# A change to a kernel

A Trainium2 kernel in Tile. Each change is traced through the code before it is run; then its result is given, and at the end why.

## The inputs

The reference program's inputs, by name, type and shape:

~~~text
x: float32 [4, 96, 64, 64]
L0_conv_ln_g: float32 [2, 96]
L0_conv_ln_b: float32 [2, 96]
L0_conv_in_w: float32 [2, 96, 384]
L0_conv_conv_w: float32 [2, 192, 4]
L0_conv_conv_b: float32 [2, 192]
L0_conv_xproj_w: float32 [2, 192, 38]
L0_conv_dt_w: float32 [2, 6, 192]
L0_conv_dt_b: float32 [2, 192]
L0_conv_A_log: float32 [2, 192, 16]
L0_conv_Dp: float32 [2, 192]
L0_conv_out_w: float32 [2, 192, 96]
L0_conv_gp_w: float32 [96, 96]
L0_conv_gp_b: float32 [96]
L0_conv_fus_w: float32 [96, 192]
L0_conv_fus_b: float32 [96]
L0_conv_bn_g: float32 [96]
L0_conv_bn_b: float32 [96]
L1_conv_norm_w: float32 [96]
L1_conv_in_proj_w: float32 [643, 96]
L1_conv_conv_w: float32 [448, 4]
L1_conv_conv_b: float32 [448]
L1_conv_dt_bias: float32 [3]
L1_conv_A_log: float32 [3]
L1_conv_D: float32 [3]
L1_conv_gnorm_w: float32 [192]
L1_conv_out_proj_w: float32 [96, 192]
L2_conv_ln_g: float32 [2, 96]
L2_conv_ln_b: float32 [2, 96]
L2_conv_in_w: float32 [2, 96, 384]
L2_conv_conv_w: float32 [2, 192, 4]
L2_conv_conv_b: float32 [2, 192]
L2_conv_xproj_w: float32 [2, 192, 38]
L2_conv_dt_w: float32 [2, 6, 192]
L2_conv_dt_b: float32 [2, 192]
L2_conv_A_log: float32 [2, 192, 16]
L2_conv_Dp: float32 [2, 192]
L2_conv_out_w: float32 [2, 192, 96]
L2_conv_gp_w: float32 [96, 96]
L2_conv_gp_b: float32 [96]
L2_conv_fus_w: float32 [96, 192]
L2_conv_fus_b: float32 [96]
L2_conv_bn_g: float32 [96]
L2_conv_bn_b: float32 [96]
L3_conv_conv_w: float32 [96, 1, 7, 7]
L3_conv_conv_b: float32 [96]
L3_conv_ln_g: float32 [96]
L3_conv_ln_b: float32 [96]
L3_conv_w1: float32 [96, 384]
L3_conv_b1: float32 [384]
L3_conv_w2: float32 [384, 96]
L3_conv_b2: float32 [96]
L3_conv_layer_scale: float32 [96, 1, 1]
~~~

## The kernel

This version passes the check below. Parts that the changes do not touch are left out, as marked.

~~~python
from contextlib import ExitStack
import numpy as np
import concourse.bass as bass
import concourse.tile as tile
from concourse import mybir
from concourse.bass import ds
from concourse.masks import make_identity
from concourse._compat import with_exitstack
F32 = mybir.dt.float32
AF = mybir.ActivationFunctionType
ALU = mybir.AluOpType
AX = mybir.AxisListType
PSUM = bass.MemoryType.PSUM
DRAM = bass.MemoryType.DRAM
B, C, HH, WW = 4, 96, 64, 64
L = HH * WW
P = 128
T = 512
NT = L // T
EPS = 1e-5
EXP_LN = "natural_log_exp_and_others"
DIN = 192
NST = 16
RANK = 6
QUART = 32
HALFP = P // 2
HALVES = (slice(0, HALFP), slice(HALFP, P))
HEIGHT = P // NST
NQU = QUART // HEIGHT
GS = 2
STEP = 2 * T
NS = L // STEP
D0 = (0, 128, 64)
DI = 192
DST = 128
NH = 3
HD = 64
CONV = DI + 2 * DST
Q = 128
NQ = L // Q
BLK = 1024
QB = BLK // Q
PAD = 3
KS = 7
HALF = KS // 2
PE_ROWS = 4
HID = 4 * C
class Consts:
    def __init__(self, tc, pool):
        nc = tc.nc
        self.act = Tables(tc)
        self.norms = [pool.tile([C, 2], F32, name=f"bn{i}") for i in range(2)]
        self.ident = pool.tile([P, P], F32, name="ident")
        make_identity(nc, self.ident)
        self.center = pool.tile([C, C], F32, name="center")
        nc.vector.tensor_scalar(self.center, self.ident[:C, :C], -1.0 / C, None, ALU.add)
        self.mean = pool.tile([C, C], F32, name="mean")
        nc.vector.memset(self.mean, 1.0 / C)
        self.eps = pool.tile([P, 1], F32, name="eps")
        nc.vector.memset(self.eps, EPS)
IN_ORDER = mybir.DependencyInfo(mybir.DependencyClass.NoSync, mybir.DependencyReason.DATA)
class Tables:
    def __init__(self, tc):
        self.tc, self.scalar = tc, tc.nc.scalar
        self.loaded = self.scalar.preload_act_table_set(EXP_LN)
        self.last = self.loaded
    def _behind(self, ins, first):
        order = mybir.DependencyInfo(mybir.DependencyClass.NoSync, mybir.DependencyReason.DATA)
        self.tc.add_manual_dep(ins.ins, first.ins.name, order, reason="table set")
    def exp_ln(self, out, in_, func, **kw):
        self.last = self.scalar.activation(out, in_, func, **kw)
        self._behind(self.last, self.loaded)
    def other(self, out, in_, func, back=True, **kw):
        ins = self.scalar.activation(out, in_, func, **kw)
        self._behind(ins, self.loaded)
        self._behind(ins, self.last)
        self.last = ins
        if not back:
            self.loaded = ins
            return
        self.loaded = self.scalar.preload_act_table_set(EXP_LN)
        self._behind(self.loaded, ins)
def rsqrt(act, out, in_, eps):
    act.exp_ln(out, in_, AF.Ln, bias=eps)
    act.exp_ln(out, out, AF.Exp, scale=-0.5)
def layernorm(nc, k, pools, src, dst, g, b, tag="ln"):
    work, psum = pools
    pc = psum.tile([P, T], F32, tag=tag, name="pc")[:C]
    nc.tensor.matmul(pc, lhsT=k.center, rhs=src, start=True, stop=True)
    sq = work.tile([C, T], F32, name="sq")
    nc.scalar.activation(sq, pc, AF.Square)
    pv = psum.tile([P, T], F32, tag=tag, name="pv")[:C]
    nc.tensor.matmul(pv, lhsT=k.mean, rhs=sq, start=True, stop=True)
    rs = work.tile([C, T], F32, name="rs")
    rsqrt(k.act, rs, pv, k.eps[:C])
    nc.vector.tensor_tensor(dst, pc, rs, ALU.mult)
    nc.gpsimd.tensor_scalar(dst, dst, g, b, ALU.mult, ALU.add)
def mamba_front(tc, k, x_in, pools, wt, parts, c, h, made):
    nc = tc.nc
    work, psum, dram = pools
# ... lines 101 to 104 left out
    def bank(name):
        return psum.tile([P, T], F32, tag="mm", name=name)
    centered, roots = [], []
    for n in range(2):
# ... lines 109 to 111 left out
        sq = work.tile([P, T], F32, tag="ua", name="sq", bufs=3)[:C]
# ... lines 113 to 117 left out
    for n in range(2):
        pv = psum.tile([P, T], F32, tag="po", name="pv", bufs=1)[:C]
        nc.tensor.matmul(pv, lhsT=k.mean, rhs=centered[n][1], start=True, stop=True)
        rs = work.tile([P, T], F32, name="rs", bufs=2)[:C]
# ... lines 122 to 133 left out
    x = made["x"] = work.tile([P, 3, T], F32, name="x", bufs=2)
# ... lines 135 to 149 left out
    z = made["z"] = work.tile([P, 3, T], F32, name="z", bufs=2)
    def gate(j):
        pz = bank("pz")
        for i in range(2):
            nc.tensor.matmul(
                pz[HALFP * i : HALFP * (i + 1)],
                lhsT=wt["in"][:, DIN + D0[j] : DIN + D0[j] + HALFP],
                rhs=h[:C, ds(3 + i * T, T)], start=True, stop=True,
            )
        nc.scalar.copy(z[:, j], pz)
    gate(0)
    yield
    dbl = work.tile([P, T], F32, name="dbl")
# ... lines 163 to 172 left out
    rows = dram.tile([P, T], F32, name="rows")
    nc.sync.dma_start(rows, dbl)
    yield
    bc = made["bc"] = work.tile([P, 2, 2, T], F32, name="bc", bufs=2)
    du = made["du"] = work.tile([P, 3, T], F32, name="du", bufs=2)
    pending, deltas = [], []
    def begin(j):
        pt = bank("pt")
        for i in range(2):
            half = ds(HALFP * i, HALFP)
            nc.tensor.matmul(
                pt[half], lhsT=wt["dt"][half, D0[j] : D0[j] + HALFP], rhs=dbl[half], start=True,
                stop=True,
            )
        pending.append(pt)
    def size(j):
        delta = work.tile([P, T], F32, name="delta", bufs=3)
        k.act.other(delta, pending[j], AF.Softplus, back=(j == 2))
        deltas.append(delta)
    def sized(j):
        nc.gpsimd.tensor_tensor(du[:, j], deltas[j], x[:, j], ALU.mult)
    def store(j):
        for name, value in (("dd", deltas[j]), ("dg", du[:, j])):
            made[name, j] = dram.tile([P, T], F32, name=f"{name}{j}")
            nc.sync.dma_start(made[name, j], value)
# ... lines 198 to 227 left out
PACE = {
# ... lines 229 to 231 left out
LEAD = 8
SKIP = ((-1, 0), (0, 1), (-2, 2))
class Scan:
    def __init__(self, tc, k, tokens, pools, sel, carry, fuse):
        self.tc, self.k, self.tokens, self.sel, self.carry = tc, k, tokens, sel, carry
        self.fuse, self.spread_out, self.reload = fuse
        self.work, self.state, self.psum = pools
        nc = tc.nc
        self.engines = [e.engine for e in (nc.tensor, nc.vector, nc.scalar, nc.gpsimd, nc.sync)]
    def load(self, g):
        for name, which in (("da", "dd"), ("du", "dg")) if g["dma"] else (("da", "dd"),):
            g[name] = self.state.tile([P, GS, T], F32, tag="da", name=name, bufs=9)
            for i in range(GS):
                r = HALFP * i + HEIGHT * g["n"]
                src = g["made"][which, g["j"]][r : r + HEIGHT].partition_broadcast(NST)
                self.tc.nc.sync.dma_start(g[name][:, i], src)
    def b_or_c(self, g, which):
        return g["made"]["bc"][:, which]
    def spread(self, g):
        nc = self.tc.nc
        g["bs"] = self.psum.tile([P, GS, T], F32, tag="bs", name="bs", bufs=2)
# ... lines 253 to 263 left out
    def product(self, g):
        if g["dma"]:
            self.tc.nc.gpsimd.tensor_tensor(g["du"], g["du"], self.b_or_c(g, 0), ALU.mult)
    def exps(self, g, out):
        n = g["n"]
        self.k.act.exp_ln(out, g["da"], AF.Exp, scale=g["wt"]["a"][:, g["j"], n : n + 1])
    def decay(self, g):
        if not g["dma"]:
            self.exps(g, g["da"])
    def scan(self, g):
        nc = self.tc.nc
        c, j = g["c"], g["j"]
        da, dbx = g["terms"]
        if not g["dma"]:
            nc.vector.tensor_tensor(dbx, dbx, self.b_or_c(g, 0), ALU.mult)
        hs = self.state.tile([P, GS, T], F32, name="hs", bufs=4)
        n = g["n"]
        init = 0.0 if c == 0 else self.carry[:, j, n : n + 1]
        out, da, dbx = (x.rearrange("p i t -> p (i t)") for x in (hs, da, dbx))
        nc.vector.tensor_tensor_scan(out, da, dbx, init, ALU.mult, ALU.add)
        g["hs"] = hs
    def after(self, g):
        nc, hs = self.tc.nc, g["hs"]
        g["hc"] = self.state.tile([P, GS, T], F32, name="hc", bufs=5)
        nc.gpsimd.tensor_tensor(g["hc"], hs, self.b_or_c(g, 1), ALU.mult)
        if g["c"] < NS - 1:
            n = g["n"]
            nc.scalar.copy(self.carry[:, g["j"], n : n + 1], hs[:, 1, T - 1 : T])
    def sums(self, g, other):
        nc = self.tc.nc
        q, j, made = g["q"], g["j"], g["made"]
        if q == 0:
            made["py"] = self.psum.tile([P, T], F32, tag="py", name="py", bufs=1)
        py = made["py"]
        for x in (other, g):
            for i in range(GS):
                nc.tensor.matmul(
                    py[ds(HALFP * i + QUART * x["half"], QUART)], lhsT=self.sel["sum"][:, q],
                    rhs=x["hc"][:, i], start=(q == 0), stop=(q == NQU - 1),
                )
    def skip(self, g):
        made, j = g["made"], g["j"]
        self.tc.nc.tensor.matmul(
            made["py"], lhsT=g["wt"]["d"][:, j], rhs=made["x"][:, j], start=False, stop=False
        )
    def close(self, g):
        j, made = g["j"], g["made"]
        if j == 0:
            made["y"] = self.work.tile([P, 3, T], F32, name="y", bufs=2)
        self.tc.nc.vector.tensor_tensor(made["y"][:, j], made["py"], made["z"][:, j], ALU.mult)
    def project(self, g, i, *parts):
        nc = self.tc.nc
        half = ds(HALFP * i, HALFP)
        for j in parts:
            if j is None:
                self.po = self.psum.tile([P, T], F32, tag="po", name="po", bufs=1)[:C]
                lhsT, rhs = g["wt"]["of_x"], self.tokens(g, i)
            else:
                lhsT, rhs = g["wt"]["out"][half, j], g["made"]["y"][half, j]
            nc.tensor.matmul(self.po, lhsT=lhsT, rhs=rhs, start=(j is None), stop=(j == 2))
    def keep(self, g, i):
        xs = self.tokens(g, i)
        if g["sub"] == 0:
            self.tc.nc.scalar.copy(xs, self.po)
        else:
            self.fuse(g, i, xs, self.po)
    def run(self, steps, wts, front, first, later):
        units = [(j, q, p) for j in range(3) for q in range(NQU) for p in range(2)]
        made = [first] + [{} for _ in steps[1:]]
        groups = [
            dict(
                b=b, sub=sub, c=c, wt=wts[sub], made=made[n], j=j, q=q, half=p, n=NQU * p + q,
                last=(q == NQU - 1 and p == 1), dma=(p == 1 and (q % 2 == 0 or (j, q) == (2, 1))),
            )
            for n, (b, sub, c) in enumerate(steps) for j, q, p in units
        ]
        total, each = len(groups), len(units)
        fronts = []
        traced = self.tc.nc.cur_bb.bb.instructions
        last = {}
        for n in range(-LEAD, total + 26):
            start = len(traced)
            if (n + LEAD) % each == 0 and (step := (n + LEAD) // each + 1) < len(steps):
                fronts.append((n, front(step, made[step])))
            def at(lag):
                return groups[n - lag] if 0 <= n - lag < total else None
            for stage, lag in (
                (self.load, -5), (self.spread, -1), (self.decay, -2), (self.after, 1),
                (self.product, -2),
            ):
                if g := at(lag):
                    stage(g)
            if g := at(0):
                self.scan(g)
            if (g := at(4)) and g["last"]:
                self.close(g)
            def completed(*stages):
                for lag, what, i, subs, *rest in stages:
                    if (g := at(lag)) and g["last"] and g["j"] == 2 and g["sub"] in subs:
                        what(g, i, *rest)
            completed(
                (22, self.keep, 1, (0, 1)), (23, self.spread_out, 1, (1,)), (24, self.reload, 1, (1,)),
                (15, self.keep, 0, (0, 1)), (16, self.spread_out, 0, (1,)),
            )
            for began, parts in fronts:
                for _ in range(PACE.get(n - began, 0)):
                    next(parts, None)
            if later and n >= later[0][0]:
                if next(later[0][1], True):
                    later.pop(0)
            for lag, j in SKIP:
                if (g := at(lag)) and g["last"] and g["j"] == j:
                    self.skip(g)
            if (g := at(3)) and g["half"]:
                self.sums(g, at(4))
            completed(
                (20, self.project, 1, (0, 1), None, 0), (21, self.project, 1, (0, 1), 1, 2),
                (8, self.project, 0, (0, 1), None), (12, self.project, 0, (0, 1), 0),
                (13, self.project, 0, (0, 1), 1), (14, self.project, 0, (0, 1), 2),
            )
            for ins in traced[start:]:
                if ins.engine not in self.engines:
                    continue
                if ins.engine in last:
                    self.tc.add_manual_dep(ins, last[ins.engine].name, IN_ORDER, reason="order")
                last[ins.engine] = ins
def mamba_weights(nc, act, ident, wpool, w, sub, wt):
    def load(name, shape):
        wt[name] = wpool.tile(shape, F32, name=f"w_{name}{sub}")
        nc.sync.dma_start(wt[name], w[name][sub])
    load("ln", [C, 2])
    load("in", [C, 2 * DIN])
    conv = wt["conv"] = wpool.tile([C + 1, 4, DIN], F32, name=f"w_conv{sub}")
# ... lines 397 to 402 left out
    xp = wt["xproj"] = wpool.tile([P, 3, 2 * QUART], F32, name=f"w_xproj{sub}")
    nc.vector.memset(xp, 0.0)
    nb = RANK + 1 + NST
    for half in HALVES:
        nc.sync.dma_start(xp[half, :, :nb], w["xproj"][sub, :HALFP, :, :nb])
        nc.sync.dma_start(xp[half, :, QUART : QUART + NST], w["xproj"][sub, :HALFP, :, nb:])
    wt["dt"] = wpool.tile([P, DIN], F32, name=f"w_dt{sub}")
# ... lines 410 to 413 left out
    d = wpool.tile([P, 3, 1], F32, name=f"w_d{sub}")
    for half in HALVES:
        nc.sync.dma_start(d[half, :, 0], w["d"][sub, :HALFP])
    yield
    wt["d"] = wpool.tile([P, 3, P], F32, name=f"w_dd{sub}")
# ... lines 419 to 421 left out
    wt["a"] = wpool.tile([P, 3, HALFP // HEIGHT], F32, name=f"w_a{sub}")
# ... lines 423 to 429 left out
    wt["out"] = wpool.tile([P, 3, C], F32, name=f"w_out{sub}")
    for half in HALVES:
# ... lines 432 to 437 left out
def mamba_fusion(ctx: ExitStack, tc, k, src, dst, w):
    nc = tc.nc
    one = ctx.enter_context(tc.tile_pool(name="m1", bufs=1))
    chunks = []
    def fetch(parts=1):
        n = len(chunks)
        if n == B * NS:
            return
        chunks.append(one.tile([C, STEP], F32, name="X", bufs=5))
        for i in range(parts):
            t = ds(i * STEP // parts, STEP // parts)
            nc.sync.dma_start(
                chunks[n][:, t], src[n // NS, :, ds(n % NS * STEP + i * STEP // parts, STEP // parts)]
            )
    fetch(2)
    work = ctx.enter_context(tc.tile_pool(name="mwork", bufs=1))
    state = ctx.enter_context(tc.tile_pool(name="mstate", bufs=3))
    psum = ctx.enter_context(tc.tile_pool(name="mps", bufs=2, space=PSUM))
    dram = ctx.enter_context(tc.tile_pool(name="mdram", bufs=3, space=DRAM))
    one7 = one.tile([P, 1], F32, name="one7")
# ... lines 458 to 463 left out
    h = one.tile([C + 1, STEP + 3], F32, name="h")
    nc.vector.memset(h[C : C + 1], 1.0)
    sel = {
        "du": one.tile([P, 2, NQU, P], F32, name="seldu"),
        "sum": one.tile([P, NQU, QUART], F32, name="selsum"),
# ... lines 469 to 475 left out
    for q in range(NQU):
        pq = psum.tile([P, T], F32, tag="mm", name="pq")[:, :QUART]
        nc.tensor.transpose(pq, sel["du"][:QUART, 0, q], k.ident[:QUART, :QUART])
        nc.vector.tensor_copy(sel["sum"][:, q], pq)
    sums, means, squares = (one.tile([C, B * NT], F32, name=n) for n in ("sums", "means", "sqs"))
    def fuse(g, i, xs, po):
        n = g["b"] * NT + 2 * g["c"] + i
        b = g["b"]
        nc.scalar.activation(
            xs, po, AF.Identity, bias=gb[:, b : b + 1], accum_out=sums[:, n : n + 1]
        )
    def tokens(g, i):
        return chunks[g["b"] * NS + g["c"]][:, ds(i * T, T)]
    def spread_out(g, i):
        n = g["b"] * NT + 2 * g["c"] + i
        xs = tokens(g, i)
        nc.scalar.mul(means[:, n : n + 1], sums[:, n : n + 1], -1.0 / T)
        sq = work.tile([P, T], F32, tag="ua", name="sqs", bufs=3)[:C]
        nc.scalar.activation(
            sq, xs, AF.Square, bias=means[:, n : n + 1], accum_out=squares[:, n : n + 1]
        )
        nc.sync.dma_start(dst[g["b"], :, ds(g["c"] * STEP + i * T, T)], xs)
    def reload(g, i):
        fetch()
    fus = one.tile([C, 2, C], F32, name="fus")
    vec = one.tile([C, 4], F32, name="vec")
# ... lines 502 to 504 left out
    carry = one.tile([P, 3, HALFP // HEIGHT], F32, name="carry")
    steps = [(b, sub, c) for b in range(B) for sub in range(2) for c in range(NS)]
    parts = one.tile([C, B, NT], F32, name="parts")
    def front(n, made):
        b, sub, c = steps[n]
        pooled = None if sub else parts[:, b]
        return mamba_front(
            tc, k, chunks[b * NS + c], (work, psum, dram), wts[sub], pooled, c, h, made
        )
    for _ in range(4):
        fetch()
    gsum = one.tile([C, B], F32, name="gsum")
    gp = one.tile([C, B], F32, name="gp")
    gb = one.tile([C, B], F32, name="gb")
    gpw = one.tile([C, C], F32, name="gpw")
    made = {}
    for _ in front(0, made):
        pass
    def other_weights():
        yield from mamba_weights(nc, k.act, k.ident, one, w, 1, wts[1])
        nc.sync.dma_start(gpw, w["gp_wT"])
        nc.sync.dma_start(fus, w["fus_wT"].rearrange("(q c) o -> c q o", q=2))
        nc.sync.dma_start(vec, w["vecs"])
        yield
    def folded():
        wts[1]["of_x"] = fus[:, 0]
        for j in range(3):
            pt = psum.tile([P, T], F32, tag="po", name="pt", bufs=1)[:C, :P]
            nc.tensor.transpose(pt, wts[1]["out"][:, j], k.ident)
            turned = work.tile([P, T], F32, tag="ua", name="turned", bufs=3)[:C, :P]
            nc.scalar.copy(turned, pt)
            pw = psum.tile([P, T], F32, tag="po", name="pw", bufs=1)[:, :C]
            nc.tensor.matmul(pw, lhsT=turned, rhs=fus[:, 0], start=True, stop=True)
            nc.scalar.copy(wts[1]["out"][:, j], pw)
            yield
    def pooled_rows(b):
        at = slice(b, b + 1)
        nc.vector.reduce_sum(gsum[:, at], parts[:, b], axis=AX.X)
        yield
        pg = psum.tile([P, T], F32, tag="po", name="pg", bufs=1)[:C, :1]
        nc.tensor.matmul(pg, lhsT=gpw, rhs=gsum[:, at], start=True, stop=True)
        nc.scalar.activation(gp[:, at], pg, AF.Relu, bias=vec[:, 0:1], scale=1.0 / L)
        yield
        pg = psum.tile([P, T], F32, tag="po", name="pg", bufs=1)[:C, :1]
        nc.tensor.matmul(pg, lhsT=fus[:, 1], rhs=gp[:, at], start=True, stop=True)
        nc.scalar.activation(gb[:, at], pg, AF.Identity, bias=vec[:, 1:2])
# ... lines 551 to 559 left out
    mv = one.tile([C, 3], F32, name="mv")
# ... lines 561 to 575 left out
PIECES = (
# ... lines 577 to 579 left out
XAGES = (2, 6, 10, 14, 18, 22, 26, 30)
BCAGES = (14, 19, 24, 30, 35, 40)
ZAGES = (0, 12, 20, 28)
AHEAD = 15
PARTS = ((0, 3), (3, 6), (6, 8))
HALF_X = QB // 2
class Ssd:
    def __init__(self, ctx, tc, k, src, dst, w):
# ... lines 588 to 590 left out
        one = self.one = ctx.enter_context(tc.tile_pool(name="s1", bufs=1))
        self.work = ctx.enter_context(tc.tile_pool(name="swork", bufs=2))
        self.psum = ctx.enter_context(tc.tile_pool(name="sps", bufs=2, space=PSUM))
        self.dram = ctx.enter_context(tc.tile_pool(name="sdram", bufs=2, space=DRAM))
        self.norm = one.tile([C, 1], F32, name="norm")
        nc.sync.dma_start(self.norm, w["norm"])
        self.ones = one.tile([P, P], F32, name="ones")
        nc.vector.memset(self.ones, 1.0)
        self.eps = one.tile([C, 1], F32, name="epsn")
        nc.vector.memset(self.eps, 1.1920929e-07)
        self.tri = one.tile([P, 2, Q], F32, name="tri")
# ... lines 602 to 606 left out
        self.mask = one.tile([P, 2, 1, Q], F32, name="mask")
# ... lines 608 to 610 left out
        self.xn = [one.tile([C + 1, L + 2 * PAD], F32, name=f"xn{o}") for o in range(2)]
        for x in self.xn:
            nc.vector.memset(x[:C, :PAD], 0.0)
            nc.vector.memset(x[:C, PAD + L :], 0.0)
            nc.gpsimd.memset(x[C : C + 1], 1.0)
        self.pk = None
        self.X = one.tile([C, L], F32, name="X")
# ... lines 618 to 622 left out
    def weights_of(self, w):
        nc, k, one = self.nc, self.k, self.one
        self.inw = one.tile([C + 1, 2 * DI + 2 * DST + NH], F32, name="inw")
        nc.sync.dma_start(self.inw, w["in"])
        conv = self.work.tile([P, 3 * BLK], F32, tag="pk", name="conv")
        conv = conv[:C, : 4 * DI].rearrange("c (k n) -> c k n", k=4)
        nc.sync.dma_start(conv, w["conv_wT"][:, :DI].partition_broadcast(C))
        yield
        xs = self.inw[:C, DI : 2 * DI]
        nc.vector.tensor_tensor(conv, conv, xs[:, None].to_broadcast([C, 4, DI]), ALU.mult)
        self.conv = one.tile([P, 3, DI], F32, name="sconv")
        for i, r0, r1, tap, c0 in PIECES:
            nc.sync.dma_start(self.conv[r0:r1, i], conv[c0 : c0 + r1 - r0, tap])
        self.xbias = one.tile([P, DI], F32, name="xbias")
        nc.sync.dma_start(self.xbias, w["in"][C, DI : 2 * DI].partition_broadcast(P))
        self.bcbias = one.tile([P, 2], F32, name="bcbias")
        nc.sync.dma_start(
            self.bcbias, w["in"][C, 2 * DI : 2 * DI + 2 * DST].rearrange("(q p) -> p q", q=2)
        )
        self.taps = one.tile([P, 2, 4], F32, name="taps")
        for q in range(2):
            of = w["conv_wT"][:, DI + q * DST : DI + (q + 1) * DST]
            nc.sync.dma_start(self.taps[:, q], of.rearrange("k p -> p k"))
        self.ad = one.tile([P, 2, NH], F32, name="ad")
        nc.sync.dma_start(self.ad, w["ad"].partition_broadcast(P))
        self.a = one.tile([P, 1, NH], F32, name="a")
# ... lines 649 to 651 left out
        self.opw = one.tile([P, 4, C], F32, name="opw")
        gn = one.tile([P, 4], F32, name="gn")
        nc.vector.memset(self.opw, 0.0)
        nc.vector.memset(gn, 0.0)
        low, up = slice(0, HD), slice(HD, P)
        for j, rows, n, of in (
            (0, slice(0, P), slice(0, P), 0), (1, low, low, 1), (2, up, low, 0), (3, low, up, 0),
            (3, up, up, 2),
        ):
            nc.sync.dma_start(self.opw[rows, j], w["out"][n, of])
            nc.sync.dma_start(gn[rows, j : j + 1], w["gnorm"][n, of : of + 1])
        for j in range(4):
            nc.vector.tensor_scalar(
                self.opw[:, j], self.opw[:, j], gn[:, j : j + 1], 0.25, ALU.mult, ALU.mult
            )
    def bank(self, tag):
        bufs = {"front": 3, "out": 1}.get(tag, 2)
        return self.psum.tile([P, T], F32, tag=tag, name=tag, bufs=bufs)
    def begin(self):
# ... lines 671 to 678 left out
        rows = self.dram.tile([NH, L], F32, name="dtrows")
        sq, pd = {}, {}
        for n in range(NT + 4):
            if 0 <= (c := n - 4):
                row = self.work.tile([C, T], F32, tag="nsq", name="dtrow")[:NH]
                nc.scalar.copy(row, pd.pop(c))
                nc.scalar.dma_start(rows[:, ds(c * T, T)], row)
            if n < NT:
                x = self.X[:, ds(n * T, T)]
                nc.scalar.activation(x, x, AF.Identity, bias=self.bn[1], scale=self.bn[0])
                nc.vector.tensor_tensor(x, x, rest[:, ds(PAD + n * T, T)], ALU.add)
                sq[n] = self.work.tile([C, T], F32, tag=("nx", "nr")[n % 2], name="sq")
                nc.scalar.activation(sq[n], x, AF.Square)
            if 0 <= (c := n - 1) < NT:
                pv = self.bank("front")[:C]
                nc.tensor.matmul(pv, lhsT=k.mean, rhs=sq[c], start=True, stop=True)
                rsqrt(k.act, sq[c], pv, self.eps)
            if 0 <= (c := n - 2) < NT:
# ... lines 697 to 703 left out
    def rmsnorm(self, b):
        nc, k = self.nc, self.k
        rows = self.dram.tile([NH, L], F32, name="dtrows")
        items = [{} for _ in range(NT)]
        def load(n, g):
            g["x"], g["res"] = (self.work.tile([C, T], F32, name=m) for m in ("nx", "nr"))
            nc.sync.dma_start(g["x"], self.raw[b, :, ds(n * T, T)])
            nc.sync.dma_start(g["res"], self.res[b, :, ds(n * T, T)])
        def affine(n, g):
            x = g["x"]
            nc.scalar.activation(x, x, AF.Identity, bias=self.bn[1], scale=self.bn[0])
        def residual(n, g):
            nc.vector.tensor_tensor(g["x"], g["x"], g["res"], ALU.add)
        def squared(n, g):
            g["sq"] = self.work.tile([C, T], F32, name="nsq")
            nc.scalar.activation(g["sq"], g["x"], AF.Square)
            nc.scalar.dma_start(self.src[b, :, ds(n * T, T)], g["x"])
        def mean(n, g):
            g["pv"] = self.bank("front")[:C]
            nc.tensor.matmul(g["pv"], lhsT=k.mean, rhs=g["sq"], start=True, stop=True)
        def root(n, g):
            rsqrt(k.act, g["sq"], g["pv"], self.eps)
        def scaled(n, g):
            xn = self.xn[0][:C, ds(PAD + n * T, T)]
            nc.vector.scalar_tensor_tensor(xn, g["x"], self.norm, g["sq"], ALU.mult, ALU.mult)
        def row(n, g):
            g["pd"] = self.step_rows(0, n)
        def stored(n, g):
            self.store_row(rows, n, g["pd"])
# ... lines 733 to 739 left out
    def store_row(self, rows, c, pd):
        row = self.work.tile([C, T], F32, tag="nsq", name="dtrow")[:NH]
        self.nc.scalar.copy(row, pd)
        self.nc.scalar.dma_start(rows[:, ds(c * T, T)], row)
    def turn(self):
# ... lines 745 to 753 left out
        rows = self.dram.tile([NH, L], F32, name="dtrows")
# ... lines 755 to 760 left out
    def step_rows(self, o, c):
        pd = self.bank("front")[:NH]
        self.nc.tensor.matmul(
            pd, lhsT=self.inw[:, DI + CONV :], rhs=self.xn[o][:, ds(PAD + c * T, T)],
            start=True, stop=True,
        )
        return pd
    def step_sizes(self, rows):
        nc, k = self.nc, self.k
        n = NQ * NH
        x, ua, lg = (
            self.work.tile([n, Q], F32, tag=m, name=m, bufs=1) for m in ("dtx", "ua", "row")
# ... lines 773 to 777 left out
        lo = self.work.tile([C, T], F32, tag="nsq", name="lo")[:n, :Q]
# ... lines 779 to 792 left out
        self.dt = self.work.tile([P, n], F32, name="dt")
        nc.vector.tensor_copy(self.dt, pt)
        yield
    def decays(self, r):
        nc, k, dt = self.nc, self.k, self.dt
        n = NQ * NH
        da, dac, dec, edac, wt, ndac, whole = (
            self.work.tile([P, n], F32, name=m)
            for m in ("da", "dac", "dec", "edac", "wt", "ndac", "whole")
        )
        coef = self.work.tile([P, NQ, 3, NH], F32, name="coef")
# ... lines 804 to 821 left out
        row = self.work.tile([n, Q], F32, name="row", bufs=1)
# ... lines 823 to 825 left out
        rows = self.dram.tile([n, Q], F32, name="rows")
# ... lines 827 to 834 left out
    def prelude(self, b, o, r):
        if r == 0:
            if (b, o) == (0, 0):
                rows = yield from self.begin()
                yield
            else:
                rows = yield from self.rmsnorm(b) if o == 0 else self.turn()
            self.ready.add((b, o))
            yield from self.step_sizes(rows)
        self.seq[b, o, r] = yield from self.decays(r)
    def stack(self, o, r, blk):
        pk = self.work.tile([P, 3 * BLK], F32, tag="pk", name="pk").rearrange(
            "p (i t) -> p i t", i=3
        )
        for i, r0, r1, tap, c0 in PIECES:
            x = self.xn[o][c0 : c0 + r1 - r0, ds(blk * BLK + (tap if r == 0 else 2 * PAD - tap), BLK)]
            self.nc.sync.dma_start(pk[r0:r1, i], x)
        return pk
    def front(self, b, o, r, blk, made, following):
# ... lines 854 to 856 left out
        plan = {}
        def at(age, what, *args):
            plan.setdefault(age, []).append((what, args))
        held = {}
        order = range(QB) if r == 0 else range(QB - 1, -1, -1)
        def start():
            made["x"], made["bc"] = [], []
            if r == 1:
                made["z"] = self.z[blk]
            held["pk"] = self.pk
            self.pk = None
        def channels(m):
            p = held["x", m] = self.bank("front")[:, :DI]
            for i in range(3):
                nc.tensor.matmul(
                    p, lhsT=held["pk"][:, i, ds(order[m] * Q, Q)], rhs=self.conv[:, i],
                    start=(i == 0), stop=(i == 2),
                )
        def biased(m):
            half, i = divmod(m, HALF_X)
            if i == 0:
                made["x"].append(self.work.tile([P, HALF_X, DI], F32, name=f"x{half}"))
            nc.vector.tensor_tensor(made["x"][half][:, i], held.pop(("x", m)), self.xbias, ALU.add)
        def project(i):
            q, (m0, m1) = i % 2, PARTS[i // 2]
            t0, n = min(order[m0], order[m1 - 1]) * Q, (m1 - m0) * Q
            p = self.bank("front")
            nc.tensor.matmul(
                p[:, : n + 3], lhsT=self.inw[:C, 2 * DI + q * DST : 2 * DI + (q + 1) * DST],
                rhs=xn[:C, ds(base + t0 + (0 if r == 0 else PAD), n + 3)], start=True, stop=True,
            )
            shifts = [p[:, ds(tap if r == 0 else 3 - tap, n)] for tap in range(4)]
            held["bc", i] = n, shifts
        def begin(i):
            q, (n, shifts) = i % 2, held["bc", i]
            if q == 0:
                made["bc"].append(self.work.tile([P, 2, n], F32, name=f"bc{i // 2}"))
            out = made["bc"][i // 2][:, q]
            held["bc", i] = out, shifts
            nc.vector.tensor_scalar(
                out, shifts[3], self.taps[:, q, 3:4], self.bcbias[:, q : q + 1], ALU.mult, ALU.add
            )
        def convolve(i, tap):
            q, (out, shifts) = i % 2, held["bc", i]
            nc.vector.scalar_tensor_tensor(
                out, shifts[tap], self.taps[:, q, tap : tap + 1], out, ALU.mult, ALU.add
            )
        def gates(c):
            if c == 0:
                made["z"] = self.z[blk] = self.work.tile([P, QB, DI], F32, name="z", bufs=L // BLK + 1)
            p = held["z", c] = self.bank("front")[:, : 2 * DI]
            for i in range(2):
                nc.tensor.matmul(
                    p[:, i * DI : (i + 1) * DI],
                    lhsT=xn[:C, ds(PAD + base + (c + i) * Q, Q)], rhs=self.inw[:C, :DI],
                    start=True, stop=True,
                )
        def gated(c):
            z = made["z"][:, c : c + 2]
            nc.scalar.copy(z.rearrange("p c n -> p (c n)"), held.pop(("z", c)))
        def silu(tiles):
            for n, t in enumerate(tiles):
                k.act.other(t, t, AF.Silu, back=(n == len(tiles) - 1))
        def silu_x():
            silu(made["x"] + [made["z"]] * (r == 0))
        def silu_bc():
            silu(made["bc"])
        def load():
            if following and following[:2] in self.ready:
                self.pk = self.stack(*following[1:])
        def turned(m):
            if m == 0:
                made["bt"] = self.work.tile([P, QB, DST], F32, name="bt")
            p = held["bt", m] = self.bank("front")
            for i in range(4):
                nc.tensor.transpose(
                    p[:, i * Q : (i + 1) * Q], self.part_of(made, r, m + i)[:, 0], k.ident
                )
        def kept(m):
            bt = made["bt"][:, m : m + 4]
            nc.scalar.copy(bt.rearrange("p c n -> p (c n)"), held.pop(("bt", m)))
        at(0, start)
        for m, age in enumerate(XAGES):
            at(age + 1, biased, m)
        for i, age in enumerate(BCAGES):
            at(age + 1, begin, i)
            for tap in range(3):
                at(age + 2 + tap, convolve, i, tap)
        if r == 0:
            for i, age in enumerate(ZAGES):
                at(age + 1, gated, 2 * i)
        for m, age in enumerate(XAGES):
            at(age, channels, m)
        for i, age in enumerate(BCAGES):
            at(age, project, i)
        if r == 0:
            for i, age in enumerate(ZAGES):
                at(age, gates, 2 * i)
        at(24, load)
        at(36, silu_x)
        at(46, silu_bc)
        for m in (0, 4):
            at(57 + m // 4, kept, m)
            at(56 + m // 4, turned, m)
        return plan
    @staticmethod
    def part_of(made, r, m):
        n, (m0, m1) = next((n, x) for n, x in enumerate(PARTS) if m < x[1])
        return made["bc"][n][:, :, ds((m - m0 if r == 0 else m1 - 1 - m) * Q, Q)]
    def sums_to(self, g):
        dr = self.work.tile([P, 2 * NH, Q], F32, name="dr", bufs=3)
        n = (g["blk"] * QB + g["c"] // 2 * 2) * NH
        self.nc.sync.dma_start(
            dr.rearrange("p n t -> p (n t)"),
            self.seq_of(g)["rows"][n : n + 2 * NH].rearrange("n t -> (n t)").partition_broadcast(P),
        )
        g["pair"]["dr"] = dr
    def seq_of(self, g):
        return self.seq[g["b"], g["o"], g["r"]]
    def mask_of(self, g):
        seg = g["seg"] = self.work.tile([P, NH, Q], F32, name="seg", bufs=6)
        self.nc.gpsimd.tensor_tensor(
            seg, g["pair"]["dr"][:, ds(g["c"] % 2 * NH, NH)],
            self.mask[:, g["r"]].to_broadcast([P, NH, Q]), ALU.add,
        )
    def decay(self, g):
        seg, n0 = g["seg"], (g["blk"] * QB + g["c"]) * NH
        ndac = self.seq_of(g)["ndac"]
        for h in range(NH):
            self.k.act.exp_ln(seg[:, h], seg[:, h], AF.Exp, bias=ndac[:, n0 + h : n0 + h + 1])
    def scores(self, g, halves):
        bm, cm = (self.part_of(g["made"], g["r"], g["m"])[:, q] for q in range(2))
        g["cb"] = halves[:, 0, :Q]
        self.nc.tensor.matmul(g["cb"], lhsT=bm, rhs=cm, start=True, stop=True)
    def weights(self, g):
        seg = g["seg"]
        self.nc.vector.tensor_tensor(
            seg, seg, g["cb"][:, None].to_broadcast([P, NH, Q]), ALU.mult
        )
    def inputs(self, g):
        c, made = g["c"], g["made"]
        xs = self.work.tile([P, 3, NH, HD], F32, name="xs", bufs=3)
        half, i = divmod(g["m"], HALF_X)
        x = made["x"][half][:, i].rearrange("p (k h d) -> p k h d", k=1, h=NH)
        coef = self.seq_of(g)["coef"][:, g["blk"] * QB + c, :, :, None]
        self.nc.gpsimd.tensor_tensor(
            xs, x.to_broadcast([P, 3, NH, HD]), coef.to_broadcast([P, 3, NH, HD]), ALU.mult
        )
        g["xs"] = xs.rearrange("p k h d -> p k (h d)")
    @staticmethod
    def heads(a):
        return a.rearrange("p (h d) -> p h d", h=NH)
    def by_head(self, g, m):
        n = (g["blk"] * QB + g["c"]) * NH
        return self.seq_of(g)[m][:, n : n + NH, None].to_broadcast([P, NH, HD])
    def state(self, g, halves):
        if g["last"]:
            return
        g["st"] = halves[:, 1, :DI]
        self.nc.tensor.matmul(
            g["st"], lhsT=g["made"]["bt"][:, g["m"]], rhs=g["xs"][:, 1], start=True, stop=True
        )
    def decayed(self, g, before):
        if g["last"]:
            return
        g["prev"] = self.work.tile([P, DI], F32, name="prev", bufs=3)
        if not g["first"]:
            self.nc.gpsimd.tensor_tensor(
                self.heads(g["prev"]), self.heads(before["prev"]), self.by_head(g, "dec"), ALU.mult
            )
    def update(self, g):
        if g["last"]:
            return
        if g["first"]:
            self.nc.vector.tensor_copy(g["prev"], g["st"])
        else:
            self.nc.vector.tensor_tensor(g["prev"], g["prev"], g["st"], ALU.add)
    def carried(self, g, before):
        g["py"] = self.bank("y")
        if not g["first"]:
            self.nc.tensor.matmul(
                g["py"][:, DI : 2 * DI], lhsT=self.part_of(g["made"], g["r"], g["m"])[:, 1],
                rhs=before["prev"], start=True, stop=True,
            )
    def within(self, g):
        for h in range(NH):
            ch = slice(HD * h, HD * h + HD)
            self.nc.tensor.matmul(
                g["py"][:, ch], lhsT=g["seg"][:, h], rhs=g["xs"][:, 0, ch], start=True, stop=True
            )
    def decayed_out(self, g):
        g["y"] = self.work.tile([P, DI], F32, name="y", bufs=3)
        if not g["first"]:
            self.nc.vector.tensor_tensor(
                self.heads(g["y"]), self.heads(g["py"][:, DI : 2 * DI]), self.by_head(g, "edac"),
                ALU.mult,
            )
    def skip(self, g):
        if not g["first"]:
            self.nc.gpsimd.tensor_tensor(g["y"], g["y"], g["xs"][:, 2], ALU.add)
    def gate(self, g):
        nc, pair, c = self.nc, g["pair"], g["c"]
        if "yz" not in pair:
            pair["yz"] = self.work.tile([P, 2, DI], F32, name="yz", bufs=3)
            pair["ssq"] = self.work.tile([P, 2], F32, name="ssq", bufs=3)
        py = g["py"][:, :DI]
        nc.vector.tensor_tensor(py, g["xs"][:, 2] if g["first"] else g["y"], py, ALU.add)
        nc.vector.tensor_tensor(pair["yz"][:, c % 2], py, g["made"]["z"][:, c], ALU.mult)
    def square(self, g):
        yz, ssq, i = g["pair"]["yz"], g["pair"]["ssq"], g["c"] % 2
        self.nc.scalar.activation(g["y"], yz[:, i], AF.Square, accum_out=ssq[:, i : i + 1])
    def scale(self, g):
        nc, k = self.nc, self.k
        yz, ssq = g["pair"]["yz"], g["pair"]["ssq"]
        k.act.exp_ln(ssq, ssq, AF.Ln, scale=1.0 / DI, bias=k.eps)
        k.act.exp_ln(ssq, ssq, AF.Exp, scale=-0.5)
    def scaled(self, g):
        yz, ssq = g["pair"]["yz"], g["pair"]["ssq"]
        for n in range(2):
            self.nc.gpsimd.tensor_scalar(yz[:, n], yz[:, n], ssq[:, n : n + 1], None, ALU.mult)
    def by_channels(self, g):
        yz = g["pair"]["yz"]
        pt = g["pair"]["pt"] = self.bank("out")
        for n in range(3):
            tok = yz.rearrange("p i n -> p (i n)")[:, n * P : (n + 1) * P]
            self.nc.tensor.transpose(pt[:, n * Q : (n + 1) * Q], tok, self.k.ident)
    def turned(self, g):
        yt = g["pair"]["yt"] = self.work.tile([P, 3, Q], F32, name="yt")
        self.nc.vector.tensor_copy(yt.rearrange("p i n -> p (i n)"), g["pair"]["pt"][:, : 3 * Q])
    def project(self, g):
        yt = g["pair"]["yt"]
        po = g["pair"]["po"] = self.bank("out")[:C, : 2 * Q]
        for n in range(2):
            for m in range(2):
                self.nc.tensor.matmul(
                    po[:, n * Q : (n + 1) * Q], lhsT=self.opw[:, (0, 1, 3, 2)[2 * n + m]],
                    rhs=yt[:, (0, 1, 2, 1)[2 * n + m]], start=(m == 0), stop=(m == 1),
                )
    def finish(self, g):
        b, o, blk, i, po = g["b"], g["o"], g["blk"], g["c"] // 2, g["pair"]["po"]
        if b != self.batch:
            self.switch(b)
        t0 = blk * BLK + 2 * i * Q
        X = self.X
        if o == 0:
            x = X[:, ds(t0, 2 * Q)]
        else:
            x = X.rearrange("c (h w) -> c w h", w=WW)[:, ds(t0 // HH, 2 * Q // HH)]
            po = po.rearrange("c (w h) -> c w h", h=HH)
        self.nc.vector.tensor_tensor(x, x, po, ALU.add)
    def switch(self, b):
        parts = [ds(i * BLK, BLK) for i in range(L // BLK)]
        if self.batch is not None:
            for t in parts:
                self.nc.sync.dma_start(self.dst[self.batch, :, t], self.X[:, t])
        if b is not None:
            for t in parts:
                self.nc.sync.dma_start(self.X[:, t], self.src[b, :, t])
        self.batch = b
    def run(self):
        nc = self.nc
        nblk = L // BLK
        steps = [
            (b, o, r, blk if r == 0 else nblk - 1 - blk)
            for b in range(B) for o in range(2) for r in range(2) for blk in range(nblk)
        ]
        made = [{} for _ in steps]
        chunks = []
        for n, (b, o, r, blk) in enumerate(steps):
            for m in range(QB):
                pair = {} if m % 2 == 0 else pair
                chunks.append(dict(
                    b=b, o=o, r=r, blk=blk, m=m, c=m if r == 0 else QB - 1 - m, made=made[n], pair=pair,
                    first=(m == 0 and n % nblk == 0), last=(m == QB - 1 and n % nblk == nblk - 1),
                    second=(m % 2 == 1),
                ))
        def front(n):
            return self.front(*steps[n], made[n], steps[n + 1] if n + 1 < len(steps) else None)
        def advance(plan, age):
            for what, args in plan.pop(age, ()):
                what(*args)
# ... lines 1138 to 1148 left out
        for age in range(60):
# ... lines 1150 to 1159 left out
        for n in range(-8, len(chunks) + 7):
            def at(lag):
                return chunks[n - lag] if 0 <= n - lag < len(chunks) else None
# ... lines 1163 to 1170 left out
            def prepare():
                if n >= 0 and preludes:
                    ahead = 5 if steps[preludes[0][0]][2] == 0 else 2
                    if n // QB >= preludes[0][0] - ahead:
                        if next(preludes[0][1], True):
                            preludes.pop(0)
            def fill(point):
                for start, plan in fronts:
                    advance(plan, 4 * n + point - start)
# ... lines 1180 to 1197 left out
            if g := at(-2):
                self.inputs(g)
            if (g := at(3)) and g["second"]:
                self.scaled(g)
            if g := at(1):
# ... lines 1203 to 1210 left out
            if g := at(0):
                self.decayed_out(g)
            if (g := at(2)) and g["second"]:
                self.scale(g)
            fill(2)
            if (g := at(4)) and g["second"]:
                self.by_channels(g)
            if (g := at(5)) and g["second"]:
                self.project(g)
            if g := at(-1):
# ... lines 1221 to 1223 left out
            if g := at(-4):
                self.mask_of(g)
            if (g := at(-6)) and not g["second"]:
# ... lines 1227 to 1229 left out
            for ins in traced[began:]:
                if ins.engine not in engines:
                    continue
                if ins.engine in last:
                    self.tc.add_manual_dep(ins, last[ins.engine].name, IN_ORDER, reason="order")
# ... lines 1235 to 1237 left out
def ssd(ctx: ExitStack, tc, k, src, dst, w):
    Ssd(ctx, tc, k, src, dst, w).run()
@with_exitstack
def convnext(ctx: ExitStack, tc, k, src, out, w):
    raw, before, (bn_scale, bn_shift), src = src
    nc = tc.nc
    one = ctx.enter_context(tc.tile_pool(name="c1", bufs=1))
    work = ctx.enter_context(tc.tile_pool(name="cwork", bufs=2))
    psum = ctx.enter_context(tc.tile_pool(name="cps", bufs=2, space=PSUM))
    wide, strip, groups = WW + KS - 1, T // WW, C // QUART
    high = 4 * strip
    bands = [one.tile([C, (high + KS - 1) * wide + QUART], F32, name=f"band{i}") for i in range(4)]
    images = [x[:, : (high + KS - 1) * wide].rearrange("c (h w) -> c h w", w=wide) for x in bands]
    for x in bands:
        nc.gpsimd.memset(x, 0.0)
    units = [(b, i) for b in range(B) for i in range(2)]
    def load(n):
        b, half = units[n]
        edges = (0, 8, 16, 24, 32, 35) if half == 0 else (29, 32, 40, 48, 56, 64)
        for y0, y1 in zip(edges, edges[1:]):
            size = (y1 - y0) * WW
            t = ds(y0 * WW, size)
            x, r = (work.tile([C, T], F32, name=m, bufs=3)[:, :size] for m in ("raw", "before"))
# ... lines 1261 to 1271 left out
    taps = one.tile([P, groups, PE_ROWS, 2], F32, name="taps")
    nc.vector.memset(taps, 0.0)
    kern = one.tile([P, groups, KS * KS], F32, name="kern")
    conv_b = one.tile([P, groups], F32, name="conv_b")
# ... lines 1276 to 1284 left out
    quad = one.tile([P, 1, QUART], F32, name="quad")
# ... lines 1286 to 1288 left out
    diag = one.tile([P, groups * PE_ROWS * 2, QUART], F32, name="diag")
# ... lines 1290 to 1297 left out
    def stack(i):
        n, g = items[i]
        band = bands[n % 4][QUART * g : QUART * (g + 1)]
        shifted = work.tile([P, size], F32, name="shifted", bufs=4)
        strips = work.tile([P, below], F32, name="strips", bufs=4)
# ... lines 1303 to 1316 left out
    ):
        wt[name] = one.tile(shape, F32, name=f"c_{name}")
        nc.sync.dma_start(wt[name], w[name])
    ln_g, ln_b, b2, scale = (wt["vecs"][:, i : i + 1] for i in range(1, 5))
    shift = one.tile([C, 1], F32, name="shift")
    nc.vector.tensor_tensor(shift, b2, scale, ALU.mult)
    pb = psum.tile([P, T], F32, tag="hid", name="pb", bufs=3)[:, : HID // P]
# ... lines 1324 to 1329 left out
    def first_taps(i):
        g = items[i][1]
        acc = work.tile([P, T], F32, name="acc", bufs=6)
        p = psum.tile([P, T], F32, name="dw")
# ... lines 1334 to 1345 left out
    def other_taps(i):
# ... lines 1347 to 1356 left out
        if g == 0:
            turned.append(work.tile([C, 4, T], F32, name="turned"))
# ... lines 1359 to 1362 left out
    def bank(tag, bufs):
        return psum.tile([P, T], F32, tag=tag, name=tag, bufs=bufs)
    def center(n, s):
        pc = bank("ln", 2)[:C]
        nc.tensor.matmul(pc, lhsT=k.center, rhs=turned[n][:, s], start=True, stop=True)
        sq = work.tile([C, T], F32, name="sq")
        nc.scalar.activation(sq, pc, AF.Square)
        return pc, sq
    def variance(sq):
        pv = bank("ln", 2)[:C]
        nc.tensor.matmul(pv, lhsT=k.mean, rhs=sq, start=True, stop=True)
        rs = work.tile([C, T], F32, name="rs")
        rsqrt(k.act, rs, pv, k.eps[:C])
        return rs
    def normed(pc, rs):
        hn = work.tile([C, T], F32, name="hn")
        nc.vector.tensor_tensor(hn, pc, rs, ALU.mult)
        return hn
    def mlp(n):
        b, half = units[n]
# ... lines 1383 to 1391 left out
        for s in range(4):
# ... lines 1393 to 1395 left out
            g = work.tile([P, HID // P, T], F32, name="g")
# ... lines 1397 to 1410 left out
            for j in range(HID // P):
# ... lines 1412 to 1416 left out
                if j == HID // P - 1:
                    y = work.tile([C, T], F32, name="y", bufs=3)
# ... lines 1419 to 1426 left out
        for last, at in stored:
            nc.sync.dma_start(out[b, :, at], last)
    accs, turned = [], []
# ... lines 1430 to 1458 left out
def program(ctx: ExitStack, tc, ins, out):
    nc = tc.nc
    const = ctx.enter_context(tc.tile_pool(name="const", bufs=1))
    dram = ctx.enter_context(tc.tile_pool(name="xdram", bufs=1, space=DRAM))
    k = Consts(tc, const)
    w = [{n[3:]: a for n, a in ins.items() if n.startswith(f"L{i}_")} for i in range(4)]
    x = [ins["x"]] + [dram.tile([B, C, L], F32, name=f"x{i}") for i in range(1, 4)] + [out]
    for i, block in ((0, ssd), (2, convnext)):
        raw = dram.tile([B, C, L], F32, name=f"raw{i}")
        norm = mamba_fusion(tc, k, x[i], raw, w[i])
        block(tc, k, (raw, x[i], norm, x[i + 1]), x[i + 2], w[i + 1])
def _pack(x):
    def tiles(a):
        rows = [a[:, :128], np.concatenate([a[:, 128:], a[:, :64]], axis=1), a[:, 64:]]
        return np.stack(rows, axis=2)
# ... lines 1474 to 1495 left out
    def halves(a):
        gap = np.zeros_like(a[128:])
        rest = [np.concatenate([a[128:], gap]), np.concatenate([gap, a[128:]])]
        return np.stack([a[:128]] + rest, axis=1)
# ... lines 1500 to 1518 left out
def kernel(**inputs):
# ... lines 1520 to 1523 left out
    ins = {
        n: nc.dram_tensor(f"in_{n}", a.shape, mybir.dt.from_np(a.dtype), kind="ExternalInput").ap()
        for n, a in arrays.items()
    }
    out = nc.dram_tensor("out", (B, C, L), F32, kind="ExternalOutput").ap()
# ... lines 1529 to 1533 left out
~~~

## The check

Each version is built for the chip and then run in the instruction-level simulator with its race detector on. The run must end, and the outputs must be finite and agree with the reference within bounds. A version can fail by a data race, a semaphore race, a deadlock, NaN or inf, wrong values, a read of memory that it has not written, or a refusal by the build. The simulator fills memory that was never written with NaN and refuses most reads of bytes that still belong to an earlier tile. Tile gives a tile its slot at its first write; tiles of one tag take their slots in the order in which the code first writes them, while other ready work may be reordered; a deadlock over slots is found when the kernel is built. The race detector takes semaphore waits and drains, with what follows from them, as order. Queue order serves between TensorE's matmuls and transposes, except in the row-tile case below; on another engine it does not order a compute instruction's write after an earlier compute instruction's read, whatever the distance. It also counts as data races, when nothing orders them, two engines on one PSUM bank and 32-partition quadrant, reads included; two matmuls from different row tiles of one tiling mode into one bank and quadrant; and two Pool instructions in which different Q7 cores both read or both write the same 16 partitions, the cores being counted from each operand's start partition. A wait on an engine's compute instruction covers its earlier compute instructions. Most reads of SBUF or PSUM bytes last written under another tensor's name are refused, padding included.

## Change 1, to the kernel above

~~~diff
--- before.py
+++ after.py
@@ -649,18 +649,13 @@
         k.act.exp_ln(self.a[:, 0], self.ad[:, 0], AF.Exp)
         nc.vector.tensor_scalar_mul(self.a, self.a, -1.0)
         yield
-        self.opw = one.tile([P, 4, C], F32, name="opw")
-        gn = one.tile([P, 4], F32, name="gn")
-        nc.vector.memset(self.opw, 0.0)
-        nc.vector.memset(gn, 0.0)
+        self.opw = one.tile([P, 2, C], F32, name="opw")
+        gn = one.tile([P, 2], F32, name="gn")
         low, up = slice(0, HD), slice(HD, P)
-        for j, rows, n, of in (
-            (0, slice(0, P), slice(0, P), 0), (1, low, low, 1), (2, up, low, 0), (3, low, up, 0),
-            (3, up, up, 2),
-        ):
+        for j, rows, n, of in ((0, slice(0, P), slice(0, P), 0), (1, low, low, 1), (1, up, up, 2)):
             nc.sync.dma_start(self.opw[rows, j], w["out"][n, of])
             nc.sync.dma_start(gn[rows, j : j + 1], w["gnorm"][n, of : of + 1])
-        for j in range(4):
+        for j in range(2):
             nc.vector.tensor_scalar(
                 self.opw[:, j], self.opw[:, j], gn[:, j : j + 1], 0.25, ALU.mult, ALU.mult
             )
@@ -903,7 +898,7 @@
             )
         def gates(c):
             if c == 0:
-                made["z"] = self.z[blk] = self.work.tile([P, QB, DI], F32, name="z", bufs=L // BLK + 1)
+                made["z"] = self.z[blk] = self.work.tile([P, QB, DI], F32, name="z", bufs=L // BLK)
             p = held["z", c] = self.bank("front")[:, : 2 * DI]
             for i in range(2):
                 nc.tensor.matmul(
@@ -974,7 +969,7 @@
     def seq_of(self, g):
         return self.seq[g["b"], g["o"], g["r"]]
     def mask_of(self, g):
-        seg = g["seg"] = self.work.tile([P, NH, Q], F32, name="seg", bufs=6)
+        seg = g["seg"] = self.work.tile([P, NH, Q], F32, name="seg", bufs=7)
         self.nc.gpsimd.tensor_tensor(
             seg, g["pair"]["dr"][:, ds(g["c"] % 2 * NH, NH)],
             self.mask[:, g["r"]].to_broadcast([P, NH, Q]), ALU.add,
@@ -1077,8 +1072,7 @@
     def by_channels(self, g):
         yz = g["pair"]["yz"]
         pt = g["pair"]["pt"] = self.bank("out")
-        for n in range(3):
-            tok = yz.rearrange("p i n -> p (i n)")[:, n * P : (n + 1) * P]
+        for n, tok in enumerate((yz[:, 0, :P], yz[:, 1, :P], yz[:, :, P:])):
             self.nc.tensor.transpose(pt[:, n * Q : (n + 1) * Q], tok, self.k.ident)
     def turned(self, g):
         yt = g["pair"]["yt"] = self.work.tile([P, 3, Q], F32, name="yt")
@@ -1086,12 +1080,13 @@
     def project(self, g):
         yt = g["pair"]["yt"]
         po = g["pair"]["po"] = self.bank("out")[:C, : 2 * Q]
+        self.nc.tensor.matmul(po, lhsT=self.opw[:, 0], rhs=yt[:, :2], start=True, stop=False)
         for n in range(2):
-            for m in range(2):
-                self.nc.tensor.matmul(
-                    po[:, n * Q : (n + 1) * Q], lhsT=self.opw[:, (0, 1, 3, 2)[2 * n + m]],
-                    rhs=yt[:, (0, 1, 2, 1)[2 * n + m]], start=(m == 0), stop=(m == 1),
-                )
+            half = ds(HD * n, HD)
+            self.nc.tensor.matmul(
+                po[:, n * Q : (n + 1) * Q], lhsT=self.opw[half, 1], rhs=yt[half, 2], start=False,
+                stop=True,
+            )
     def finish(self, g):
         b, o, blk, i, po = g["b"], g["o"], g["blk"], g["c"] // 2, g["pair"]["po"]
         if b != self.batch:
@@ -1221,9 +1216,9 @@
                 self.update(g)
             if g := at(0):
                 self.skip(g)
-            if g := at(-4):
+            if g := at(-5):
                 self.mask_of(g)
-            if (g := at(-6)) and not g["second"]:
+            if (g := at(-7)) and not g["second"]:
                 self.sums_to(g)
             fill(3)
             fronts = [f for f in fronts if f[1]]
~~~

### Trace

1. The diff, hunk by hunk.
 - `weights_of`: `opw` goes from [P,4,C] to [P,2,C] and `gn` from [P,4] to [P,2]. Both memsets go. Three row pieces are loaded instead of five.
 - `gates`: tag `z` goes from L // BLK + 1 = 5 slots to 4.
 - `mask_of`: tag `seg` goes from 6 slots to 7.
 - `by_channels`: the transposes read `yz[:, 0, :P]`, `yz[:, 1, :P]` and `yz[:, :, P:]`.
 - `project`: one full matmul covers 256 columns of `po`, then two K=64 matmuls with start=False cover 128 columns each.
 - `run`: `mask_of` moves from lag -4 to -5 and `sums_to` from -6 to -7.

2. Does removing the memsets leave unwritten bytes? For j=0 the rows are 0..127. For j=1 `low` is rows 0..63 and `up` is rows 64..127. Both columns of `opw` and of `gn` are therefore written in full by the DMAs before `tensor_scalar` reads them, under the same names. There is no hole. The memset-to-DMA ordering that disappears protected nothing else.

3. Are the values in `opw` right? `halves` yields a[:128] at index 0, a[128:] on rows 0..63 at index 1, and a[128:] on rows 64..127 at index 2. The old products are consistent with `out` and `gnorm` being packed this way; the calls themselves are left out. New `opw[:, 1]` then holds channels 128..191 twice, once per half.
 Transpose 2 takes [P,2,64], so its partitions 0..63 are token tile 0's channels 128..191 and 64..127 are token tile 1's. Token tile n needs half n of `yt[:, 2]` times half n of `opw[:, 1]`, which is what the two matmuls compute. `yt[:, :2]` is [P,2,128], 256 columns in the order token 0, token 1, matching `po`. The arithmetic agrees with the old one.

4. Are the new operands legal? `yz[:, :, P:]` keeps its partitions in dim 0 and has a free pattern of step 192 count 2, step 1 count 64: 128 columns. `yt[:, :2]` is contiguous, 256 columns, at most 512. `opw[half, 1]` and `yt[half, 2]` both start at partition 0 or both at 64. `po` is 256 × 4 = 1024 bytes, inside one bank. No printed line shows how the builder checks a three-dimensional transpose operand, and the Trainium skill does not say; nothing in the hardware rules forbids it.

5. Does `z` with 4 slots deadlock? A sequence has four r=0 blocks; the r=1 blocks read them in the order 3, 2, 1, 0. The exact front start is in left-out lines, but AHEAD = 15 suggests that the next sequence's block 0 begins about 15 chunks before its first chunk, that is around the second chunk of r=1 block 1.
 By then old z3 is finished, and z2 ended a chunk or so before. Eight chunks later new block 1 begins, during r=1 block 0, when z3, z2 and z1 have been released against two needed. Slots come from a free pool rather than a fixed rotation, so the new block may take z3's slot. Under rotation, new block 1 with five slots would have waited for z0 already in the earlier version. On this estimate four slots suffice.

6. Does the earlier mask starve? Chunk m has its `dr` requested at n=m-7 and its masks at m-5 and m-4, the same two-iteration gap as before. For m=0 the first request is at n=-7, and the loop starts at -8. `seg` lives one iteration longer and has one slot more. Readiness of `self.seq` one iteration earlier depends on generator yields in left-out lines; nothing printed shows it missing. For r=1 an even m gives an odd c, and `c // 2 * 2` still names the pair.

7. Space: `z` loses 8 × 192 × 4 = 6144 bytes per partition, `seg` gains 3 × 128 × 4 = 1536, `opw` loses 768. The total shrinks.

8. Accumulation bits in `project`: the first matmul has start=True over all 256 columns of the [C, 256] tile. It clears the bank's bits on quadrants 0 to 2 and sets those of its columns. The next two have start=False and add onto set bits, each on its own 128 columns. No later start in the bank clears them. As far as these bits go, partial sums are safe if the writes are ordered.

9. Are those writes ordered? With n=0, `half` = ds(0, 64): stationary [64, 96] and moving [64, 128] at partitions 0..63, the row tile at row 0. With n=1, `half` = ds(64, 64): the row tile at row 64. Both have K=64 and M=96, so one tiling mode. Both write `po`, partitions 0..95, quadrants 0, 1 and 2, in the same bank; only the columns differ (0..127 and 128..255).
 The Trainium skill's PSUM page says that different row tiles cannot access one PSUM bank at the same time, that software must keep them apart, and that two such writes into one bank and quadrant raise a collision, with disjoint addresses no protection.

10. Does anything stand between the two? They are consecutive TensorE instructions in the loop, with no read of `po` between. What orders them is the IN_ORDER dependency, class NoSync, plus queue order. Tile gives these two TensorE instructions queue order alone, which does not serve across row tiles of one tiling mode in one bank and quadrant. The full K=128 matmul comes before both, not between them.
 Other K=64 users avoid this. In `begin` of the front, half i writes `pt[half]`, so quadrants 0-1 against 2-3. In `Scan.project`, each `po` tile takes one `half` only. The old `project` used K=128 throughout with zero rows in `opw`, which kept a single row position. That protection went with the four-column layout.

11. Weighing: the values, coverage, accumulation bits, slots and lags close on the printed lines, with small doubts over the three-dimensional operand and the unseen run lines. The row-tile pair in `project` occurs for every pair of chunks, on every schedule. The forecast is a data race on the `out` bank between the two K=64 matmuls, at the first pair projected.

Verdict before the run: it fails with a data race (chance of passing: 7 in 100).

### Result

The version was refused by the build.

~~~text
AssertionError: matmul: the stationary operand (lhsT) lowers to [[384, 128], [192, 2], [1, 64]], which must be a [K, M] pattern with exactly one free dimension (got 3 dims including the partition dim); slice or rearrange lhsT so its free dims merge (the compiler back end: "RHS AP can only have one free dimension")
  line 1464, in program: block(tc, k, (raw, x[i], norm, x[i + 1]), x[i + 2], w[i + 1])
  line 1234, in ssd: Ssd(ctx, tc, k, src, dst, w).run()
  line 1212, in run: self.by_channels(g)
  line 1076, in by_channels: self.nc.tensor.transpose(pt[:, n * Q : (n + 1) * Q], tok, self.k.ident)
~~~

## Trying a fix

The message's three-entry pattern is the third `tok` in `by_channels`, `yz[:, :, P:]`: 384 elements per partition of `yz` over 128 partitions, then step 192 count 2 and step 1 count 64. The two free dims cannot merge, because 2 × 96 lies between 64-column tails, and the transpose takes `tok` as stationary operand. The changed `enumerate` line set it off. Each tail alone has one free dim. Step 9 names a second fault waiting in `project`: K=64 matmuls at rows 0 and 64 into one `po` bank. A repair must cure both. Stacking the tails on partitions 0..63 and 64..127 would keep that collision, so both go to partitions 0..63, in separate columns of `pt`; one K=64 matmul then serves both tokens with the two-column `opw`.

~~~diff
--- before.py
+++ after.py
@@ -1073,19 +1073,22 @@
         yz = g["pair"]["yz"]
         pt = g["pair"]["pt"] = self.bank("out")
-        for n, tok in enumerate((yz[:, 0, :P], yz[:, 1, :P], yz[:, :, P:])):
-            self.nc.tensor.transpose(pt[:, n * Q : (n + 1) * Q], tok, self.k.ident)
+        for n in range(2):
+            self.nc.tensor.transpose(pt[:, n * Q : (n + 1) * Q], yz[:, n, :P], self.k.ident)
+        for n in range(2):
+            self.nc.tensor.transpose(
+                pt[:HD, (2 + n) * Q : (3 + n) * Q], yz[:, n, P:], self.k.ident
+            )
     def turned(self, g):
-        yt = g["pair"]["yt"] = self.work.tile([P, 3, Q], F32, name="yt")
-        self.nc.vector.tensor_copy(yt.rearrange("p i n -> p (i n)"), g["pair"]["pt"][:, : 3 * Q])
+        yt = g["pair"]["yt"] = self.work.tile([P, 4, Q], F32, name="yt")
+        pt, flat = g["pair"]["pt"], yt.rearrange("p i n -> p (i n)")
+        self.nc.vector.tensor_copy(flat[:, : 2 * Q], pt[:, : 2 * Q])
+        self.nc.vector.tensor_copy(flat[:HD, 2 * Q :], pt[:HD, 2 * Q :])
     def project(self, g):
         yt = g["pair"]["yt"]
         po = g["pair"]["po"] = self.bank("out")[:C, : 2 * Q]
         self.nc.tensor.matmul(po, lhsT=self.opw[:, 0], rhs=yt[:, :2], start=True, stop=False)
-        for n in range(2):
-            half = ds(HD * n, HD)
-            self.nc.tensor.matmul(
-                po[:, n * Q : (n + 1) * Q], lhsT=self.opw[half, 1], rhs=yt[half, 2], start=False,
-                stop=True,
-            )
+        self.nc.tensor.matmul(
+            po, lhsT=self.opw[:HD, 1], rhs=yt[:HD, 2:], start=False, stop=True
+        )
     def finish(self, g):
         b, o, blk, i, po = g["b"], g["o"], g["blk"], g["c"] // 2, g["pair"]["po"]
~~~

Every stationary operand now has one free dim, and the projection has no row tile at 64. `pt` uses exactly 4 × 128 = 512 columns, one bank; the copies skip its unwritten partitions. `yt` grows by 512 bytes in each of 2 slots, far below what `z` frees. A K=64 matmul accumulating after a K=96 one has a precedent in `Scan.project`. What remains is the four `z` slots and the earlier masks, which rest on left-out schedule lines; a pass is likelier. Chance of passing: 81 in 100.

The patched version passed the check.

The run confirms that the patched version builds and passes; it was not run on a chip. The patch cures the refused operand. No run tested the `project` hunk alone, so the predicted race stays unproven. The tails lie 128 elements apart, their starts 192; "2 × 96 lies between" is false. Given up are the three-transpose form and the single copy. The `(1, up, up, 2)` rows are now loaded and scaled but never multiplied.

## Why change 1 failed

The deciding rule is the build's own: outside `perf_mode=DoubleRow`, a stationary operand must be a [K, M] pattern whose free dims merge into a single one, and `nc.tensor.transpose` passes its input as that operand. Before the change, `yz.rearrange("p i n -> p (i n)")[:, n * P : (n + 1) * P]` kept to it, because the whole tile flattens into one row and each third of that row is one contiguous run.

On a chip. The build refuses this version, so no program exists and nothing reaches a chip.

The trace in hindsight. Step 4 went wrong. It computed the pattern correctly, "step 192 count 2, step 1 count 64", then passed it with "nothing in the hardware rules forbids it", treating the lack of a found rule as permission. Since `out = in.T @ identity`, `tok` is a stationary [K, M] matrix, so whether its free dims merge was the question to settle.

Step 11 ranked the race as met first. A refusal while building comes before any race, and it reduced this operand to a "small doubt".

The second fault of steps 9 and 10, two K=64 matmuls from row tiles 0 and 64 into one bank and the same quadrants of `po`, agrees with the check and with the Trainium skill's PSUM page, but no run showed it. The patched version does not have it: its `project` follows the full matmul with one K=64 matmul on rows 0 to 63.

To carry over. When a change gives a TensorE transpose or matmul a new stationary slice, write out its steps and counts and check that all free dims merge into one; a slice such as `yz[:, :, P:]`, which takes a contiguous run of several elements, short of the whole inner dim, at more than one outer index, does not.
